# A change to a kernel

A Trainium2 kernel in raw Bass. Each change is traced through the code before it is run; then its result is given, and at the end why.

## The inputs

The reference program's inputs, by name, type and shape:

~~~text
x: float32 [64, 32, 128]
ctx_1024: float32 [64, 257, 128]
mask_Bx1xSxS2_ik1: int32 [64, 1, 32, 257]
L0_xattn_Wq: float32 [128, 128]
L0_xattn_bq: float32 [128]
L0_xattn_Wk: float32 [128, 128]
L0_xattn_bk: float32 [128]
L0_xattn_Wv: float32 [128, 128]
L0_xattn_bv: float32 [128]
L0_xattn_Wo: float32 [128, 128]
L0_xattn_bo: float32 [128]
L0_attn_Wqkv: float32 [128, 384]
L0_attn_bqkv: float32 [384]
L0_attn_W1p: float32 [128, 64]
L0_attn_W2p: float32 [128, 64]
L0_attn_plucker_scale: float32 [16]
L0_attn_Wout: float32 [128, 128]
L0_attn_bout: float32 [128]
L0_ffn_gate_w: float32 [8, 128]
L0_ffn_w13_weight: float32 [8, 512, 128]
L0_ffn_w2_weight: float32 [8, 128, 256]
L1_xattn_W_q: float32 [128, 128]
L1_xattn_b_q: float32 [128]
L1_xattn_W_k: float32 [128, 128]
L1_xattn_b_k: float32 [128]
L1_xattn_W_v: float32 [128, 128]
L1_xattn_b_v: float32 [128]
L1_xattn_W_o: float32 [128, 128]
L1_xattn_b_o: float32 [128]
L1_attn_W1: float32 [128, 384]
L1_attn_b1: float32 [384]
L1_attn_W2: float32 [128, 128]
L1_attn_b2: float32 [128]
L1_ffn_W_router: float32 [128, 8]
L1_ffn_b_router: float32 [8]
L1_ffn_W1: float32 [8, 128, 512]
L1_ffn_b1: float32 [8, 512]
L1_ffn_W2: float32 [8, 512, 128]
L1_ffn_b2: float32 [8, 128]
~~~

## The kernel

This version passes the check below. Parts that the changes do not touch are left out, as marked.

~~~python
from contextlib import ExitStack
import concourse.bass as bass
from concourse import mybir
F32 = mybir.dt.float32
I32 = mybir.dt.int32
ALU = mybir.AluOpType
ACT = mybir.ActivationFunctionType
X = mybir.AxisListType.X
B, S, SK, D = 64, 32, 257, 128
H, DH = 16, 8
GB = 4
NG = B // GB
J = 4
NGR = H // J
U = GB * NGR
KM = 256
E_N = 8
F0, F1 = 256, 512
EPS = 1e-5
BIG = 1e9
LOWEST = 3.0e38
STREAMS = 2
CONST = {}
_at = 0
for _n, _w in (("ident", 128), ("head_q", 4), ("head_qn", 4), ("quad", 4), ("fold", 32), ("causal0", 32),
               ("tril", 32), ("causal1", 32), ("order8", 128), ("order4", 32), ("tail_block", 512),
               ("jmat", 96), ("head_p", 4), ("group_p", 4), ("half", 1), ("mhalf", 1), ("eps", 1)):
    CONST[_n] = (_at, _at + _w)
    _at += _w
NCONST = _at
BCOL = {n: k for k, n in enumerate(("bq0", "bk0", "bv0", "bq1", "bk1", "bv1",
                                    "sq0", "sk0", "sv0", "sq1", "sk1", "sv1", "plucker"))}
NBCOL = len(BCOL) + 4 * E_N
BROW = {"o0": 0, "so0": 128, "o1": 256, "so1": 384, "router": 512}
NBROW = 520
def stream_steps(s):
    out = [("mask", s, 0, 0)]
    out += [("kproj", s, l, c) for l in range(2) for c in range(2)]
    out += [("vproj", s, 0, c) for c in range(4)]
    out += [("kvtail", s, 0, 0)]
    for l in range(2):
        out += [("ln", s, l, 0), ("lnT", s, l, 0), ("qproj", s, l, 0)]
        lead = 4
        for w in range(U // 2 + 3):
            if w < U // 2:
                out += [("scores", s, l, 2 * w), ("scores", s, l, 2 * w + 1)]
            if 1 <= w <= U // 2:
                out += [("ptrans", s, l, w - 1)]
            if 2 <= w <= U // 2 + 1:
                out += [("pv", s, l, w - 2)]
            if w == U // 2:
                out += [("tailT", s, l, 0)]
        out += [("tailV", s, l, 0), ("norm", s, l, 0), ("oT", s, l, 0), ("oproj", s, l, 0)]
        out += [("ln", s, l, 1), ("lnT", s, l, 1), ("qk", s, l, 0), ("vrep", s, l, 0)]
        if l == 0:
            out += [("lines", s, l, 0), ("linesT", s, l, 0), ("jlines", s, l, 0)]
        out += [("sscore", s, l, 0), ("sptrans", s, l, 0), ("spv", s, l, 0),
                ("norm", s, l, 1), ("oT", s, l, 1), ("oproj", s, l, 1)]
        out += [("ln", s, l, 2), ("lnT", s, l, 2), ("route", s, l, 0)]
        for e in range(E_N + 1):
            if e < E_N:
                out += [("up", s, l, e)]
            if e:
                out += [("down", s, l, e - 1)]
        if l == 1:
            out += [("wT", s, l, 0), ("wb2", s, l, 0)]
    out += [("store", s, 0, 0)]
    return out
FILLS = ("kproj", "vproj", "kvtail", "lnT", "qproj", "scores", "ptrans", "tailT", "oT", "oproj", "qk", "vrep",
         "lines", "linesT", "jlines", "sscore", "sptrans", "route", "up", "down", "wT", "wb2")
STEP_TIME = {"mask": 0.1, "kproj": 0.85, "vproj": 0.85, "kvtail": 0.4, "ln": 1.2, "lnT": 0.8, "qproj": 1.4,
             "scores": 0.45, "ptrans": 0.25, "pv": 0.45, "tailT": 0.6, "tailV": 0.5, "norm": 1.0, "oT": 1.0,
             "oproj": 0.8, "qk": 1.8, "vrep": 0.9, "lines": 3.0, "linesT": 1.0, "jlines": 1.0, "sscore": 4.0,
             "sptrans": 1.2, "spv": 0.9, "route": 3.0, "up": 0.9, "down": 0.3, "wT": 0.6, "wb2": 0.4, "store": 0.1}
LAG = 22.0
def build_order():
    timed = []
    for s in range(STREAMS):
        t = s * LAG
        for k, step in enumerate(stream_steps(s)):
            timed.append((t, s, k, step))
            t += STEP_TIME[step[0]]
    return [step for _, _, _, step in sorted(timed)]
WCOL = {}
_at = 0
for _n, _w in (("q0", 128), ("k0", 128), ("q1", 128), ("k1", 128), ("v01", 256), ("o0", 128), ("o1", 128),
# ... lines 87 to 90 left out
WSQ = _at
SETUP_LOADS = 5
EXPERT_LOADS = 4
def perceiver(nc, x_d, ctx_d, mask_d, wsq_d, w13_d, w2a_d, w1_d, w2b_d, const_d, bcol_d, brow_d, b2_d, out_d):
    order = build_order()
# ... lines 96 to 98 left out
    before = {}
    last = [None] * ring
    fills = [step for step in order if step[0] in FILLS]
    for n, step in enumerate(fills):
        bank_of[step] = n % ring
        before[step] = last[n % ring]
        last[n % ring] = step
    with ExitStack() as ctx:
        def sb(name, shape, dt=F32):
            return ctx.enter_context(nc.sbuf_tensor(name, shape, dt))
        def each(name, shape, dt=F32):
            return [sb(f"{name}{s}", shape, dt) for s in range(STREAMS)]
        def sem(name):
            return ctx.enter_context(nc.semaphore(name))
        def sems(name):
            return [sem(f"{name}{s}") for s in range(STREAMS)]
        bank = [ctx.enter_context(nc.psum_tensor(f"bank{k}", [128, 512], F32)) for k in range(ring)]
        attn_out = [ctx.enter_context(nc.psum_tensor(f"attn_out{s}", [128, 512], F32)) for s in range(STREAMS)]
        cst = sb("cst", [128, NCONST])
        bcol = sb("bcol", [128, NBCOL])
        brow = sb("brow", [128, NBROW])
# ... lines 120 to 126 left out
        def c(name, rows=128):
            a, b = CONST[name]
            return cst[0:rows, a:b]
        def w(name):
            a, b = WCOL[name]
            return wsq[:, a:b]
        def bc(name, rows=128):
            return bcol[0:rows, BCOL[name]:BCOL[name] + 1]
        ident = c("ident")
# ... lines 136 to 143 left out
        KT = each("KT", [128, 2, GB, SK])
        V = each("V", [128, 2 * GB, 2, 128])
# ... lines 146 to 151 left out
        xn = each("xn", [128, D])
        xnT = each("xnT", [128, D])
        qs = each("qs", [128, 256])
        BQ = each("BQ", [128, GB, J, S])
        P = each("P", [128, U, SK])
        def over_weights(s, k, rows, *shape):
            names = "a b c"[:2 * len(shape) - 1]
            sizes = dict(zip(names.split(), shape))
            return (P[s][0:rows, :, :].rearrange("p u k -> p (u k)")[:, 512 * k:512 * k + 512]
                    .rearrange(f"p ({names}) -> p {names}", **sizes))
        xnR = [over_weights(s, 0, 128, GB, NGR, S) for s in range(STREAMS)]
        KB = [over_weights(s, 1, 128, GB, NGR, S) for s in range(STREAMS)]
        VB = [over_weights(s, 2, 128, GB, NGR, 32) for s in range(STREAMS)]
        sS = [over_weights(s, 3, 128, U, S) for s in range(STREAMS)]
        sP = [over_weights(s, 4, 128, U, S) for s in range(STREAMS)]
        LQ = [over_weights(s, 5, 96, GB, J, S) for s in range(STREAMS)]
        LK = [over_weights(s, 6, 96, GB, NGR, S) for s in range(STREAMS)]
# ... lines 169 to 173 left out
        PT = each("PT", [128, 2, 512])
        tT = each("tT", [U, 128])
        On = each("On", [128, 512])
        OT = each("OT", [128, 128])
# ... lines 178 to 186 left out
        sc = each("sc", [128, E_N])
        sc2 = each("sc2", [128, E_N])
        col = each("col", [128, 4])
# ... lines 190 to 194 left out
        HT = PT
# ... lines 196 to 200 left out
        kT_done, v_done, kvtail_done, vtail_done = sems("kT_done"), sems("v_done"), sems("kvtail_done"), sems("vtail_done")
        stats_done, mean_done, eps_done, rstd_done = sems("stats_done"), sems("mean_done"), sems("eps_done"), sems("rstd_done")
        xn_done, xnT_done, xnR_done = sems("xn_done"), sems("xnT_done"), sems("xnR_done")
        q_done, qk_done, bq_done, kb_done, vb_done = sems("q_done"), sems("qk_done"), sems("bq_done"), sems("kb_done"), sems("vb_done")
        max_done, exp_done = sems("max_done"), sems("exp_done")
        pt_act, pt_vec, pv_done, tail_done = sems("pt_act"), sems("pt_vec"), sems("pv_done"), sems("tail_done")
        attn_done, rsum_done, wsel_done, on_done, oT_done = (
            sems("attn_done"), sems("rsum_done"), sems("wsel_done"), sems("on_done"), sems("oT_done"))
# ... lines 209 to 211 left out
        soft, sexp_done, spt_done = sems("softmax_step"), sems("sexp_done"), sems("spt_done")
        route_step, gate_exp, comb_done, comT_done = sems("route_step"), sems("gate_exp"), sems("comb_done"), sems("comT_done")
# ... lines 214 to 216 left out
        def at(i, l, n, k):
            return i * (2 * n) + (l * n + k)
        def wait(eng, semaphore, value):
            if not (isinstance(value, int) and value <= 0):
                eng.wait_ge(semaphore, value)
        def fill_count(step):
            n = fills.index(step)
            return n // ring + 1, (len(fills) - 1 - n % ring) // ring + 1
        def wait_full(eng, i, step):
            k, n = fill_count(step)
            eng.wait_ge(bank_full[bank_of[step]], i * n + k)
        def read(step):
            kind, s, l, m = step
            return {
                "kproj": (kT_done[s], 4, 2 * l + m + 1), "vproj": (v_done[s], 4, m + 1),
                "kvtail": (kvtail_done[s], 3, 3), "lnT": (xnT_done[s], 6, 3 * l + m + 1),
                "qproj": (q_done[s], 2, l + 1),
                "scores": (max_done[s], 2 * U, m + 1) if l == 0 else (exp_done[s], 2 * U, U + m + 1),
                "ptrans": (pt_act[s] if m % 2 else pt_vec[s], U // 2, l * U // 4 + m // 2 + 1),
                "tailT": (tail_done[s], 2, l + 1), "oT": (oT_done[s], 4, 2 * l + m + 1),
                "oproj": (x_done[s], 21, 10 * l + m + 1), "qk": (qk_done[s], 2, l + 1),
                "vrep": (vb_done[s], 2, l + 1), "lines": (p4_done[s], 1, 1), "linesT": (lT_done[s], 1, 1),
                "jlines": (lq_done[s], 2, 2), "sscore": (soft[s], 7, 1 + 3 * l),
                "sptrans": (spt_done[s], 2, l + 1), "route": (route_step[s], ROUTE_N, 1 + l * ROUTE_0),
                "up": ((h_vec[s], 12, m + 1) if l == 0 else (h_act[s], 4, m // 2 + 1) if m % 2 else
                       (h_vec[s], 12, 8 + m // 2 + 1)),
                "down": (x_done[s], 21, 10 * l + 3 + m), "wT": (comT_done[s], 1, 1), "wb2": (x_done[s], 21, 21),
            }[kind]
        def pt_ready(i, s, l, m):
            semaphore, n, k = read(("ptrans", s, l, m))
            return semaphore, i * n + k
        def wait_empty(eng, i, step):
            if before[step] is not None:
                semaphore, n, k = read(before[step])
                eng.wait_ge(semaphore, i * n + k)
            else:
                semaphore, n, k = read(last[bank_of[step]])
                wait(eng, semaphore, i * n)
        @block.sync
        def _(sp):
            for dst, src in ((cst[:, :], const_d), (bcol[:, :], bcol_d), (brow[:, :], brow_d), (wsq[:, :], wsq_d),
                             (b2[:, :], b2_d)):
                sp.dma_start(dst, src).then_inc(constants_in, 16)
            def load(i):
                for s in range(STREAMS):
                    wait(sp, xpb_done[s], i * 4)
                    sp.dma_start(xin[s][:, :], x_d[i * STREAMS + s]).then_inc(x_in[s], 16)
                    wait(sp, kvtail_done[s], i * 3)
                    wait(sp, v_done[s], i * 4)
                    wait(sp, kT_done[s], i * 4)
                    sp.dma_start(ctxT[s][:, :], ctx_d[i * STREAMS + s]).then_inc(ctx_in[s], 16)
                    wait(sp, max_done[s], i * (2 * U) - U)
                    for j in range(J):
                        sp.dma_start(maskb[s][32 * j:32 * j + 32, :, :],
                                     mask_d[i * STREAMS + s].rearrange("b q k -> q b k")).then_inc(mask_in[s], 16)
            load(0)
            for dst, src in ((w13[:, :, :], w13_d), (w2a[:, :, :, :], w2a_d), (w1[:, :, :], w1_d),
                             (w2b[:, :, :, :], w2b_d)):
                sp.dma_start(dst, src).then_inc(experts_in, 16)
            def store(i):
                for s in range(STREAMS):
                    sp.wait_ge(x_done[s], i * 21 + 21)
                    sp.dma_start(out_d[i * STREAMS + s], xs[s][:, :]).then_inc(x_out[s], 16)
            with sp.Fori(1, turns) as i:
                load(i)
                store(i - 1)
            store(turns - 1)
            for s in range(STREAMS):
                sp.wait_ge(x_out[s], turns * 16)
        @block.gpsimd
        def _(pool):
            pool.wait_ge(constants_in, 16 * SETUP_LOADS)
            nc.gpsimd.tensor_scalar(jscaled[:, :], c("jmat", 96), bc("plucker", 96), None,
                                    ALU.mult).then_inc(jscaled_done, 1)
            def taken():
                pool.sem_inc(pool_took, 1)
            def turn(i):
                for kind, s, l, m in order:
                    if kind == "mask":
                        pool.wait_ge(mask_in[s], i * 64 + 64)
                        taken()
                        nc.gpsimd.tensor_scalar(mbias[s], maskb[s][:, :, :], 0, BIG, ALU.is_equal,
                                                ALU.mult).then_inc(mask_bias[s], 1)
                    elif kind == "ln":
                        pool.wait_ge(mean_done[s], at(i, l, 3, m + 1))
                        nc.gpsimd.tensor_tensor(veps[s][:, :], mv[s][:, 1:2], c("eps"), ALU.add).then_inc(eps_done[s], 1)
                        pool.wait_ge(eps_done[s], at(i, l, 3, m + 1))
                        nc.gpsimd.tensor_tensor(rstd[s][:, :], veps[s][:, :], c("mhalf"),
                                                ALU.pow).then_inc(rstd_done[s], 1)
                        if m < 2:
                            src = xin[s] if (l, m) == (0, 0) else xs[s]
                            row = BROW[("o" if m == 0 else "so") + str(l)]
                            nc.gpsimd.tensor_tensor(xpb[s][:, :], src[:, :], brow[:, row:row + D],
                                                    ALU.add).then_inc(xpb_done[s], 1)
                    elif kind == "lnT" and m == 1:
                        pool.wait_ge(xnT_done[s], at(i, l, 3, 2))
                        taken()
                        nc.gpsimd.tensor_copy(xnR[s][:, :, :, :],
                                              xnT[s][:, :].rearrange("p (b s) -> p b s", b=GB).unsqueeze(2)
                                              .broadcast_to((128, GB, NGR, S))).then_inc(xnR_done[s], 1)
                    elif kind == "lines":
                        pool.wait_ge(p4_done[s], i + 1)
                        nc.gpsimd.tensor_tensor(pa[s][:, :], p4[s][:, 0, :], p4[s][:, 1, :],
                                                ALU.mult).then_inc(lines_step[s], 1)
                        nc.gpsimd.tensor_tensor(pb[s][:, :], p4[s][:, 2, :], p4[s][:, 3, :],
                                                ALU.mult).then_inc(lines_step[s], 1)
                        pool.wait_ge(lines_step[s], i * 6 + 2)
                        nc.gpsimd.tensor_tensor(ln6[s][:, :], pa[s][:, :], pb[s][:, :],
                                                ALU.subtract).then_inc(lines_step[s], 1)
                        pool.wait_ge(lines_step[s], i * 6 + 3)
                        nc.gpsimd.tensor_tensor(lsq[s][:, :], ln6[s][:, :], ln6[s][:, :],
                                                ALU.mult).then_inc(lines_step[s], 1)
                        pool.wait_ge(lss_done[s], i + 1)
                        nc.gpsimd.tensor_tensor(lnn[s][:, :], lss[s][:, :], c("half").broadcast_to((128, H)),
                                                ALU.pow).then_inc(lines_step[s], 1)
                        pool.wait_ge(lrn_done[s], i * 2 + 2)
                        nc.gpsimd.tensor_tensor(pa[s][:, :].rearrange("p (h c) -> p h c", c=6),
                                                ln6[s][:, :].rearrange("p (h c) -> p h c", c=6),
                                                lrn[s][:, :].unsqueeze(2).broadcast_to((128, H, 6)),
                                                ALU.mult).then_inc(lines_step[s], 1)
            turn(0)
            with pool.Fori(1, turns) as i:
                turn(i)
        @block.tensor
        def _(pe):
            pe.wait_ge(constants_in, 16 * SETUP_LOADS)
            pe.wait_ge(jscaled_done, 1)
            def turn(i):
                for step in order:
# ... lines 346 to 366 left out
                    elif kind == "lnT":
                        pe.wait_ge(xn_done[s], at(i, l, 3, m + 1))
                        nc.tensor.transpose(ps[:, 0:128], xn[s][:, :], ident).then_inc(full, 1)
                    elif kind == "qproj":
                        pe.wait_ge(xnT_done[s], at(i, l, 3, 1))
                        nc.tensor.matmul(ps[:, 0:128], w(f"q{l}"), xnT[s][:, :], start=True,
                                         stop=True).then_inc(full, 1)
                    elif kind == "scores":
                        b, g = divmod(m, NGR)
                        if m == 0:
                            pe.wait_ge(bq_done[s], at(i, l, 2, 1))
                            pe.wait_ge(kT_done[s], i * 4 + 4)
                            pe.wait_ge(kvtail_done[s], i * 3 + 3)
                        a = 32 * g
                        nc.tensor.matmul(ps[:, 0:SK], BQ[s][a:a + 32, b, :, :], KT[s][a:a + 32, l, b, :],
                                         start=True, stop=True).then_inc(full, 1)
                    elif kind == "ptrans":
                        pe.wait_ge(exp_done[s], at(i, l, U, 2 * m + 2))
# ... lines 385 to 435 left out
                    elif kind == "linesT":
                        pe.wait_ge(lines_step[s], i * 6 + 6)
                        nc.tensor.transpose(ps[0:96, 0:128], pa[s][:, :], ident).then_inc(full, 1)
                    elif kind == "jlines":
                        pe.wait_ge(lT_done[s], i + 1)
                        nc.tensor.matmul(ps[0:96, 0:128], jscaled[:, :], lT[s][:, :], start=True,
                                         stop=True).then_inc(full, 1)
                    elif kind == "sscore":
                        pe.wait_ge(bq_done[s], at(i, l, 2, 2))
                        pe.wait_ge(kb_done[s], at(i, l, 1, 1))
                        if l == 0:
                            pe.wait_ge(lq_done[s], i * 2 + 2)
# ... lines 448 to 468 left out
                    elif kind == "route":
                        pe.wait_ge(xnT_done[s], at(i, l, 3, 3))
                        nc.tensor.matmul(ps[:, 0:E_N], xnT[s][:, :], w(f"gate{l}"), start=True,
                                         stop=True).then_inc(full, 1)
                    elif kind == "up":
                        if isinstance(i, int) and m == 0:
                            pe.wait_ge(experts_in, 16 * EXPERT_LOADS)
                        wt = w13 if l == 0 else w1
                        for k in range(4):
# ... lines 478 to 482 left out
                        semaphore, n, k = read(("up", s, l, m))
# ... lines 484 to 499 left out
        def _(act):
            act.wait_ge(constants_in, 16 * SETUP_LOADS)
            def turn(i):
                for step in order:
# ... lines 504 to 506 left out
                    if kind == "kproj":
                        wait_full(act, i, step)
                        nc.scalar.activation(KT[s][:, l, 2 * m:2 * m + 2, 0:KM],
                                             ps[:, :].rearrange("p (b k) -> p b k", b=2), ACT.Identity,
                                             bias=bc(f"bk{l}")).then_inc(kT_done[s], 1)
                    elif kind == "lnT":
                        wait_full(act, i, step)
                        nc.scalar.copy(xnT[s][:, :], ps[:, 0:128]).then_inc(xnT_done[s], 1)
                    elif kind == "qproj":
                        wait_full(act, i, step)
                        nc.scalar.activation(qs[s][:, 0:128], ps[:, 0:128], ACT.Identity,
                                             bias=bc(f"bq{l}")).then_inc(q_done[s], 1)
                    elif kind == "scores":
                        act.wait_ge(max_done[s], at(i, l, U, m + 1))
                        if l == 0:
                            nc.scalar.activation(P[s][:, m, :], P[s][:, m, :], ACT.Exp, bias=nmax[s][:, m:m + 1],
# ... lines 523 to 583 left out
        def _(dve):
            dve.wait_ge(constants_in, 16 * SETUP_LOADS)
            def taken():
                dve.sem_inc(dve_took, 1)
            def ranks(i, s, start, src, n, const):
                a = src.unsqueeze(1).broadcast_to((128, n, n))
                b = src.unsqueeze(2).broadcast_to((128, n, n))
                cm = cmp8[s][:, 0:n, :, 0:n]
                nc.vector.tensor_tensor(cm[:, :, 0, :], a, b, ALU.is_ge)
                nc.vector.tensor_tensor(cm[:, :, 1, :], a, b, ALU.is_gt).then_inc(route_step[s], 1)
                dve.wait_ge(route_step[s], start + 1)
                nc.vector.tensor_tensor(cm, cm, c(const).rearrange("p (e a f) -> p e a f", e=n, a=2),
                                        ALU.mult).then_inc(route_step[s], 1)
                dve.wait_ge(route_step[s], start + 2)
                nc.vector.tensor_reduce(rank[s][:, 0:n], cm, mybir.AxisListType.XY, ALU.add).then_inc(route_step[s], 1)
                dve.wait_ge(route_step[s], start + 3)
            def turn(i):
                for step in order:
# ... lines 602 to 636 left out
                    elif kind == "lnT":
                        src = xin[s] if (l, m) == (0, 0) else xs[s]
                        dve.wait_ge(rstd_done[s], at(i, l, 3, m + 1))
                        nc.vector.tensor_scalar(xn[s][:, :], src[:, :], mv[s][:, 0:1], rstd[s][:, 0:1], ALU.subtract,
                                                ALU.mult).then_inc(xn_done[s], 1)
                    elif kind == "qproj" or kind == "qk":
                        cross = kind == "qproj"
                        dve.wait_ge(*((q_done[s], at(i, l, 1, 1)) if cross else (qk_done[s], at(i, l, 1, 1))))
                        hq = c("head_qn" if cross and l == 0 else "head_q")
                        nc.vector.tensor_tensor(
                            BQ[s][:, :, :, :],
                            qs[s][:, 0:128].rearrange("p (b s) -> p b s", b=GB).unsqueeze(2).broadcast_to((128, GB, J, S)),
                            hq.unsqueeze(1).unsqueeze(3).broadcast_to((128, GB, J, S)),
                            ALU.mult).then_inc(bq_done[s], 1)
                        if not cross:
                            nc.vector.tensor_tensor(
                                KB[s][:, :, :, :],
                                qs[s][:, 128:256].rearrange("p (b s) -> p b s", b=GB).unsqueeze(2)
                                .broadcast_to((128, GB, NGR, S)),
                                c("quad").unsqueeze(1).unsqueeze(3).broadcast_to((128, GB, NGR, S)),
                                ALU.mult).then_inc(kb_done[s], 1)
                    elif kind == "scores":
                        wait_full(dve, i, step)
                        if l == 0:
# ... lines 661 to 695 left out
                    elif kind == "oproj":
                        wait_full(dve, i, step)
                        dve.wait_ge(xpb_done[s], at(i, l, 2, m + 1))
                        if (l, m) == (0, 0):
                            wait(dve, x_out[s], i * 16)
                        nc.vector.tensor_tensor(xs[s][:, :], ps[:, 0:128], xpb[s][:, :], ALU.add).then_inc(x_done[s], 1)
                    elif kind == "vrep":
                        wait_full(dve, i, step)
                        nc.vector.tensor_tensor(VB[s][:, :, :, :], ps[:, :].rearrange("p (b g f) -> p b g f", b=GB, g=NGR),
                                                c("quad").unsqueeze(1).unsqueeze(3).broadcast_to((128, GB, NGR, 32)),
                                                ALU.mult).then_inc(vb_done[s], 1)
                    elif kind == "lines":
                        dve.wait_ge(lines_step[s], i * 6 + 4)
                        nc.vector.tensor_reduce(lss[s][:, :], lsq[s][:, :].rearrange("p (h c) -> p h c", c=6), X,
                                                ALU.add).then_inc(lss_done[s], 1)
                        dve.wait_ge(lines_step[s], i * 6 + 5)
                        nc.vector.tensor_scalar(lnn[s][:, :], lnn[s][:, :], 1e-12, None, ALU.max).then_inc(lrn_done[s], 1)
                        dve.wait_ge(lrn_done[s], i * 2 + 1)
                        nc.vector.reciprocal(lrn[s][:, :], lnn[s][:, :]).then_inc(lrn_done[s], 1)
# ... lines 715 to 751 left out
                    elif kind == "route":
                        wait_full(dve, i, step)
                        base = i * ROUTE_N + l * ROUTE_0
                        if l == 0:
                            nc.vector.tensor_reduce(col[s][:, 0:1], ps[:, 0:E_N], X, ALU.max,
                                                    negate=True).then_inc(route_step[s], 1)
                            dve.wait_ge(gate_exp[s], at(i, l, 1, 1))
                            nc.vector.tensor_reduce(col[s][:, 1:2], sc2[s][:, :], X, ALU.add).then_inc(route_step[s], 1)
                            dve.wait_ge(route_step[s], base + 2)
                            nc.vector.reciprocal(col[s][:, 2:3], col[s][:, 1:2]).then_inc(route_step[s], 1)
                            dve.wait_ge(route_step[s], base + 3)
                            nc.vector.tensor_scalar(sc[s][:, :], sc2[s][:, :], col[s][:, 2:3], None,
                                                    ALU.mult).then_inc(route_step[s], 1)
                            dve.wait_ge(route_step[s], base + 4)
                            nc.vector.tensor_reduce(gs[s][:, :], sc[s][:, :].rearrange("p (g e) -> p g e", e=2), X,
                                                    ALU.max).then_inc(route_step[s], 1)
# ... lines 768 to 772 left out
                            nc.vector.tensor_tensor(sc[s][:, :].rearrange("p (g e) -> p g e", e=2),
                                                    sc[s][:, :].rearrange("p (g e) -> p g e", e=2),
                                                    gs[s][:, :].unsqueeze(2).broadcast_to((128, 4, 2)),
                                                    ALU.mult).then_inc(route_step[s], 1)
                            dve.wait_ge(route_step[s], base + 10)
                            ranks(i, s, base + 10, sc[s][:, :], E_N, "order8")
                            nxt = base + 13
                            weights = sc[s]
                        else:
                            nc.vector.tensor_tensor(sc[s][:, :], ps[:, 0:E_N],
                                                    brow[:, BROW["router"]:BROW["router"] + E_N],
                                                    ALU.add).then_inc(route_step[s], 1)
                            dve.wait_ge(route_step[s], base + 1)
                            nc.vector.tensor_reduce(col[s][:, 0:1], sc[s][:, :], X, ALU.max,
                                                    negate=True).then_inc(route_step[s], 1)
                            ranks(i, s, base + 2, sc[s][:, :], E_N, "order8")
                            dve.wait_ge(gate_exp[s], at(i, l, 1, 1))
                            nxt = base + 5
                            weights = sc2[s]
# ... lines 792 to 837 left out
ROUTE_0, ROUTE_N = 17, 17 + 9
def constants():
    import numpy as np
    k = np.zeros((128, NCONST), np.float32)
    p = np.arange(128)
    def put(name, value):
        a, b = CONST[name]
        value = np.asarray(value, np.float32)
        k[0:value.shape[0], a:b] = value.reshape(value.shape[0], -1)
    put("ident", np.eye(128))
    own = ((p % 32)[:, None] // DH == np.arange(J)) / np.sqrt(np.float32(DH))
    put("head_q", own)
    put("head_qn", -own)
    put("quad", p[:, None] // 32 == np.arange(4))
    put("fold", p[:, None] % 32 == np.arange(32))
    tril = (np.arange(S)[None, :] <= (p % 32)[:, None]).astype(np.float32)
# ... lines 854 to 870 left out
def kernel(**inputs):
# ... lines 872 to 895 left out
    brow = np.broadcast_to(np.concatenate([a["L0_xattn_bo"], a["L0_attn_bout"], a["L1_xattn_b_o"], a["L1_attn_b2"],
                                           a["L1_ffn_b_router"]])[None, :], (128, NBROW))
# ... lines 898 to 912 left out
    aps = [nc.dram_tensor(f"{n}_in", v.shape, mybir.dt.from_np(v.dtype), kind="ExternalInput").ap() for n, v in arrays.items()]
    out = nc.dram_tensor("out", (NG, GB * S, D), F32, kind="ExternalOutput").ap()
# ... lines 915 to 918 left out
~~~

## The check

Each version is built for the chip and then run in the instruction-level simulator with its race detector on. The run must end, and the outputs must be finite and agree with the reference within bounds. A version can fail by a data race, a semaphore race, a deadlock, NaN or inf, wrong values, a read of memory that it has not written, or a refusal by the build. The simulator fills memory that was never written with NaN and refuses most reads of bytes that still belong to an earlier tile. The race detector takes semaphore waits and drains, with what follows from them, as order. Queue order serves between TensorE's matmuls and transposes, except in the row-tile case below; on another engine it does not order a compute instruction's write after an earlier compute instruction's read, whatever the distance. It also counts as data races, when nothing orders them, two engines on one PSUM bank and 32-partition quadrant, reads included; two matmuls from different row tiles of one tiling mode into one bank and quadrant; and two Pool instructions in which different Q7 cores both read or both write the same 16 partitions, the cores being counted from each operand's start partition. A wait on an engine's compute instruction covers its earlier compute instructions. Most reads of SBUF or PSUM bytes last written under another tensor's name are refused, padding included.

## Change 1, to the kernel above

~~~diff
--- before.py
+++ after.py
@@ -22,7 +22,7 @@
 STREAMS = 2
 CONST = {}
 _at = 0
-for _n, _w in (("ident", 128), ("head_q", 4), ("head_qn", 4), ("quad", 4), ("fold", 32), ("causal0", 32),
+for _n, _w in (("ident", 128), ("head_q", 4), ("head_x0", 16), ("head_x1", 16), ("quad", 4), ("fold", 32), ("causal0", 32),
                ("tril", 32), ("causal1", 32), ("order8", 128), ("order4", 32), ("tail_block", 512),
                ("jmat", 96), ("head_p", 4), ("group_p", 4), ("half", 1), ("mhalf", 1), ("eps", 1)):
     CONST[_n] = (_at, _at + _w)
@@ -33,54 +33,128 @@
 NBCOL = len(BCOL) + 4 * E_N
 BROW = {"o0": 0, "so0": 128, "o1": 256, "so1": 384, "router": 512}
 NBROW = 520
+def step_parts(kind, l, m):
+    return {
+        "mask": (("pool", 1.9), ("dve", 1.2)), "kproj": (("pe", .86), ("act", .6)), "vproj": (("pe", .86), ("dve", .65)),
+        "kvtail": (("pe", .4), ("dve", 1.7)), "ln": (("dve", .4), ("pool", 1.1)),
+        "lnT": (("dve", .3), ("pe", .11), ("act", .2 if m != 1 else .8)),
+        "qproj": (("pe", .22), ("act", .3)), "bq": (("pool", .95),), "scores": (("pe", .43), ("dve", .42), ("act", .5)),
+        "ptrans": (("pe", .43), ("act", .5) if m % 2 else ("dve", .65)), "pv": (("pe", .86),),
+        "tailT": (("pe", .11), ("act", .2)), "tailV": (("pe", .86),),
+        "norm": (("dve", .95 if m == 0 else 1.6),), "oT": (("pe", .43), ("act", .3)),
+        "oproj": (("pe", .22), ("dve", .25)), "qk": (("pe", .43), ("act", .55), ("dve", 1.3)),
+        "vrep": (("pe", .86), ("dve", .65)), "lines": (("pe", .65), ("act", .4), ("pool", 1.5)),
+        "linesN": (("dve", .2), ("pool", 3.0)), "linesU": (("dve", .3), ("pool", .35)),
+        "linesT": (("pe", .11), ("act", .2), ("dve", .65)), "jlines": (("pe", .22), ("dve", .65)),
+        "sscore": (("pe", .86 * (2 - l)), ("dve", 1.9 + .6 * l), ("act", .55)), "sptrans": (("pe", .43), ("act", .5)),
+        "spv": (("pe", .86),), "route": (("pe", .11), ("dve", .2), ("act", .1)), "pick": (("dve", 2.0 - l),),
+        "up": ((("pe", .86), ("act", .4), ("dve", .8)) if l == 0 else
+               (("pe", .86), ("act", 1.0)) if m % 2 else (("pe", .86), ("dve", 1.05))),
+        "down": (("pe", .43 * (l + 1)), ("dve", .3)), "wT": (("pe", .11), ("act", .2)),
+        "wb2": (("pe", .22), ("dve", .25)),
+    }[kind]
 def stream_steps(s):
-    out = [("mask", s, 0, 0)]
-    out += [("kproj", s, l, c) for l in range(2) for c in range(2)]
-    out += [("vproj", s, 0, c) for c in range(4)]
-    out += [("kvtail", s, 0, 0)]
+    needs = {}
+    def add(step, *after):
+        needs[(step[0], s, *step[1:])] = [(x[0], s, *x[1:]) for x in after]
+    add(("mask", 0, 0))
+    last = None
     for l in range(2):
-        out += [("ln", s, l, 0), ("lnT", s, l, 0), ("qproj", s, l, 0)]
-        lead = 4
-        for w in range(U // 2 + 3):
-            if w < U // 2:
-                out += [("scores", s, l, 2 * w), ("scores", s, l, 2 * w + 1)]
-            if 1 <= w <= U // 2:
-                out += [("ptrans", s, l, w - 1)]
-            if 2 <= w <= U // 2 + 1:
-                out += [("pv", s, l, w - 2)]
-            if w == U // 2:
-                out += [("tailT", s, l, 0)]
-        out += [("tailV", s, l, 0), ("norm", s, l, 0), ("oT", s, l, 0), ("oproj", s, l, 0)]
-        out += [("ln", s, l, 1), ("lnT", s, l, 1), ("qk", s, l, 0), ("vrep", s, l, 0)]
+        for m in range(2):
+            add(("kproj", l, m), *([last] if last else []))
+            last = ("kproj", l, m)
+    for m in range(4):
+        add(("vproj", 0, m), *([("vproj", 0, m - 1)] if m else []))
+    add(("kvtail", 0, 0))
+    for l in range(2):
+        add(("ln", l, 0), *([("down", 0, E_N - 1)] if l else []))
+        add(("lnT", l, 0), ("ln", l, 0))
+        add(("qproj", l, 0), ("lnT", l, 0))
+        for b in range(GB):
+            add(("bq", l, b), ("bq", l, b - 1) if b else ("qproj", l, 0),
+                *([("scores", l, NGR * (b - 1) - 1)] if b > 1 else []))
+        for u in range(U):
+            add(("scores", l, u), ("bq", l, u // NGR), *([("scores", l, u - 1)] if u else
+                                    [("kproj", l, 1), ("kvtail", 0, 0), ("mask", 0, 0)]))
+        for w in range(U // 2):
+            add(("ptrans", l, w), ("scores", l, 2 * w + 1), *([("ptrans", l, w - 1)] if w else []),
+                *([("pv", l, w - 2)] if w > 1 else []))
+            add(("pv", l, w), ("ptrans", l, w), *([("pv", l, w - 1)] if w else [("vproj", 0, 3)]))
+        add(("tailT", l, 0), ("scores", l, U - 1))
+        add(("tailV", l, 0), ("tailT", l, 0), ("pv", l, U // 2 - 1))
+        for m in range(2):
+            add(("norm", l, m), ("tailV", l, 0) if m == 0 else ("spv", l, 0))
+            add(("oT", l, m), ("norm", l, m))
+            add(("oproj", l, m), ("oT", l, m))
+            add(("ln", l, m + 1), ("oproj", l, m))
+            add(("lnT", l, m + 1), ("ln", l, m + 1))
+        add(("qk", l, 0), ("lnT", l, 1))
+        add(("vrep", l, 0), ("lnT", l, 1))
         if l == 0:
-            out += [("lines", s, l, 0), ("linesT", s, l, 0), ("jlines", s, l, 0)]
-        out += [("sscore", s, l, 0), ("sptrans", s, l, 0), ("spv", s, l, 0),
-                ("norm", s, l, 1), ("oT", s, l, 1), ("oproj", s, l, 1)]
-        out += [("ln", s, l, 2), ("lnT", s, l, 2), ("route", s, l, 0)]
-        for e in range(E_N + 1):
-            if e < E_N:
-                out += [("up", s, l, e)]
-            if e:
-                out += [("down", s, l, e - 1)]
-        if l == 1:
-            out += [("wT", s, l, 0), ("wb2", s, l, 0)]
-    out += [("store", s, 0, 0)]
-    return out
+            for step, before in (("lines", "lnT"), ("linesN", "lines"), ("linesU", "linesN"), ("linesT", "linesU"),
+                                 ("jlines", "linesT")):
+                add((step, 0, 0), (before, 0, 1 if before == "lnT" else 0))
+        add(("sscore", l, 0), ("qk", l, 0), *([("jlines", 0, 0)] if l == 0 else []))
+        add(("sptrans", l, 0), ("sscore", l, 0))
+        add(("spv", l, 0), ("sptrans", l, 0), ("vrep", l, 0))
+        add(("route", l, 0), ("lnT", l, 2))
+        add(("pick", l, 0), ("route", l, 0))
+        for e in range(E_N):
+            add(("up", l, e), *([("up", l, e - 1)] if e else [("lnT", l, 2)]), *([("down", l, e - 2)] if e > 1 else []))
+            add(("down", l, e), ("up", l, e), *([("down", l, e - 1)] if e else [("pick", l, 0)]))
+    add(("wT", 1, 0), ("pick", 1, 0))
+    add(("wb2", 1, 0), ("wT", 1, 0), ("down", 1, E_N - 1))
+    return needs
 FILLS = ("kproj", "vproj", "kvtail", "lnT", "qproj", "scores", "ptrans", "tailT", "oT", "oproj", "qk", "vrep",
          "lines", "linesT", "jlines", "sscore", "sptrans", "route", "up", "down", "wT", "wb2")
-STEP_TIME = {"mask": 0.1, "kproj": 0.85, "vproj": 0.85, "kvtail": 0.4, "ln": 1.2, "lnT": 0.8, "qproj": 1.4,
-             "scores": 0.45, "ptrans": 0.25, "pv": 0.45, "tailT": 0.6, "tailV": 0.5, "norm": 1.0, "oT": 1.0,
-             "oproj": 0.8, "qk": 1.8, "vrep": 0.9, "lines": 3.0, "linesT": 1.0, "jlines": 1.0, "sscore": 4.0,
-             "sptrans": 1.2, "spv": 0.9, "route": 3.0, "up": 0.9, "down": 0.3, "wT": 0.6, "wb2": 0.4, "store": 0.1}
-LAG = 22.0
+LAG = 5.0
+HOP = 0.08
 def build_order():
-    timed = []
+    needs = {}
     for s in range(STREAMS):
-        t = s * LAG
-        for k, step in enumerate(stream_steps(s)):
-            timed.append((t, s, k, step))
-            t += STEP_TIME[step[0]]
-    return [step for _, _, _, step in sorted(timed)]
+        needs |= stream_steps(s)
+    took = {x: sum(t + HOP for _, t in step_parts(x[0], x[2], x[3])) for x in needs}
+    behind = {}
+    follow = {x: [] for x in needs}
+    for x, before in needs.items():
+        for y in before:
+            follow[y].append(x)
+    def chain(x):
+        if x not in behind:
+            behind[x] = took[x] + max((chain(y) for y in follow[x]), default=0.0)
+        return behind[x]
+    free_from = {"pe": 0.0, "dve": 0.0, "act": 0.0, "pool": 0.0}
+    ends, read, order = {}, [], []
+    while len(order) < len(needs):
+        best = None
+        for x, before in needs.items():
+            if x in ends or any(y not in ends for y in before):
+                continue
+            t = max([ends[y] for y in before], default=0.0)
+            parts = step_parts(x[0], x[2], x[3])
+            start = max(t, free_from[parts[0][0]])
+            if parts[0][0] != "pe" and "pe" in dict(parts):
+                start = max(start + parts[0][1], free_from["pe"])
+            if x[0] in FILLS and len(read) >= 8 - STREAMS:
+                start = max(start, read[-(8 - STREAMS)])
+            late = max(start, free_from["pe"])
+            key = (late - free_from["pe"] > SLACK and late, -(chain(x) - LAG * x[1]), x[1], late)
+            if best is None or key < best[0]:
+                best = (key, x, t)
+        _, x, t = best
+        for engine, dur in step_parts(x[0], x[2], x[3]):
+            t = max(t, free_from[engine])
+            if engine == "pe" and x[0] in FILLS and len(read) >= 8 - STREAMS:
+                t = max(t, read[-(8 - STREAMS)])
+            t += dur
+            free_from[engine] = t
+            t += HOP
+        ends[x] = t
+        if x[0] in FILLS:
+            read.append(t)
+        order.append(x)
+    return order
+SLACK = 0.1
 WCOL = {}
 _at = 0
 for _n, _w in (("q0", 128), ("k0", 128), ("q1", 128), ("k1", 128), ("v01", 256), ("o0", 128), ("o1", 128),
@@ -152,7 +226,8 @@
         xn = each("xn", [128, D])
         xnT = each("xnT", [128, D])
         qs = each("qs", [128, 256])
-        BQ = each("BQ", [128, GB, J, S])
+        BX = each("BX", [128, 2, H, S])
+        BQ = [t[:, 0, :, :].rearrange("p (b j) s -> p b j s", b=GB) for t in BX]
         P = each("P", [128, U, SK])
         def over_weights(s, k, rows, *shape):
             names = "a b c"[:2 * len(shape) - 1]
@@ -202,6 +277,7 @@
         stats_done, mean_done, eps_done, rstd_done = sems("stats_done"), sems("mean_done"), sems("eps_done"), sems("rstd_done")
         xn_done, xnT_done, xnR_done = sems("xn_done"), sems("xnT_done"), sems("xnR_done")
         q_done, qk_done, bq_done, kb_done, vb_done = sems("q_done"), sems("qk_done"), sems("bq_done"), sems("kb_done"), sems("vb_done")
+        bx_done = sems("bx_done")
         max_done, exp_done = sems("max_done"), sems("exp_done")
         pt_act, pt_vec, pv_done, tail_done = sems("pt_act"), sems("pt_vec"), sems("pv_done"), sems("tail_done")
         attn_done, rsum_done, wsel_done, on_done, oT_done = (
@@ -229,7 +305,7 @@
             kind, s, l, m = step
             return {
                 "kproj": (kT_done[s], 4, 2 * l + m + 1), "vproj": (v_done[s], 4, m + 1),
-                "kvtail": (kvtail_done[s], 3, 3), "lnT": (xnT_done[s], 6, 3 * l + m + 1),
+                "kvtail": (kvtail_done[s], 3, 3), "lnT": (xnT_done[s], 6, 3 * l + m + 1) if m != 1 else (xnR_done[s], 2, l + 1),
                 "qproj": (q_done[s], 2, l + 1),
                 "scores": (max_done[s], 2 * U, m + 1) if l == 0 else (exp_done[s], 2 * U, U + m + 1),
                 "ptrans": (pt_act[s] if m % 2 else pt_vec[s], U // 2, l * U // 4 + m // 2 + 1),
@@ -237,7 +313,7 @@
                 "oproj": (x_done[s], 21, 10 * l + m + 1), "qk": (qk_done[s], 2, l + 1),
                 "vrep": (vb_done[s], 2, l + 1), "lines": (p4_done[s], 1, 1), "linesT": (lT_done[s], 1, 1),
                 "jlines": (lq_done[s], 2, 2), "sscore": (soft[s], 7, 1 + 3 * l),
-                "sptrans": (spt_done[s], 2, l + 1), "route": (route_step[s], ROUTE_N, 1 + l * ROUTE_0),
+                "sptrans": (spt_done[s], 2, l + 1), "route": (gate_exp[s], 2, l + 1),
                 "up": ((h_vec[s], 12, m + 1) if l == 0 else (h_act[s], 4, m // 2 + 1) if m % 2 else
                        (h_vec[s], 12, 8 + m // 2 + 1)),
                 "down": (x_done[s], 21, 10 * l + 3 + m), "wT": (comT_done[s], 1, 1), "wb2": (x_done[s], 21, 21),
@@ -251,7 +327,7 @@
                 eng.wait_ge(semaphore, i * n + k)
             else:
                 semaphore, n, k = read(last[bank_of[step]])
-                wait(eng, semaphore, i * n)
+                wait(eng, semaphore, i * n - (n - k))
         @block.sync
         def _(sp):
             for dst, src in ((cst[:, :], const_d), (bcol[:, :], bcol_d), (brow[:, :], brow_d), (wsq[:, :], wsq_d),
@@ -308,12 +384,13 @@
                             row = BROW[("o" if m == 0 else "so") + str(l)]
                             nc.gpsimd.tensor_tensor(xpb[s][:, :], src[:, :], brow[:, row:row + D],
                                                     ALU.add).then_inc(xpb_done[s], 1)
-                    elif kind == "lnT" and m == 1:
-                        pool.wait_ge(xnT_done[s], at(i, l, 3, 2))
-                        taken()
-                        nc.gpsimd.tensor_copy(xnR[s][:, :, :, :],
-                                              xnT[s][:, :].rearrange("p (b s) -> p b s", b=GB).unsqueeze(2)
-                                              .broadcast_to((128, GB, NGR, S))).then_inc(xnR_done[s], 1)
+                    elif kind == "bq":
+                        pool.wait_ge(q_done[s], at(i, l, 1, 1))
+                        if m > 1:
+                            pool.wait_ge(max_done[s], at(i, l, U, NGR * (m - 1)))
+                        nc.gpsimd.tensor_tensor(
+                            BX[s][:, m % 2, :, :], qs[s][:, 32 * m:32 * m + 32].unsqueeze(1).broadcast_to((128, H, S)),
+                            c(f"head_x{l}").unsqueeze(2).broadcast_to((128, H, S)), ALU.mult).then_inc(bx_done[s], 1)
                     elif kind == "lines":
                         pool.wait_ge(p4_done[s], i + 1)
                         nc.gpsimd.tensor_tensor(pa[s][:, :], p4[s][:, 0, :], p4[s][:, 1, :],
@@ -326,9 +403,11 @@
                         pool.wait_ge(lines_step[s], i * 6 + 3)
                         nc.gpsimd.tensor_tensor(lsq[s][:, :], ln6[s][:, :], ln6[s][:, :],
                                                 ALU.mult).then_inc(lines_step[s], 1)
+                    elif kind == "linesN":
                         pool.wait_ge(lss_done[s], i + 1)
                         nc.gpsimd.tensor_tensor(lnn[s][:, :], lss[s][:, :], c("half").broadcast_to((128, H)),
                                                 ALU.pow).then_inc(lines_step[s], 1)
+                    elif kind == "linesU":
                         pool.wait_ge(lrn_done[s], i * 2 + 2)
                         nc.gpsimd.tensor_tensor(pa[s][:, :].rearrange("p (h c) -> p h c", c=6),
                                                 ln6[s][:, :].rearrange("p (h c) -> p h c", c=6),
@@ -374,11 +453,11 @@
                     elif kind == "scores":
                         b, g = divmod(m, NGR)
                         if m == 0:
-                            pe.wait_ge(bq_done[s], at(i, l, 2, 1))
-                            pe.wait_ge(kT_done[s], i * 4 + 4)
+                            pe.wait_ge(kT_done[s], i * 4 + 2 * l + 2)
                             pe.wait_ge(kvtail_done[s], i * 3 + 3)
-                        a = 32 * g
-                        nc.tensor.matmul(ps[:, 0:SK], BQ[s][a:a + 32, b, :, :], KT[s][a:a + 32, l, b, :],
+                        if g == 0:
+                            pe.wait_ge(bx_done[s], at(i, l, GB, b + 1))
+                        nc.tensor.matmul(ps[:, 0:SK], BX[s][:, b % 2, J * g:J * g + J, :], KT[s][:, l, b, :],
                                          start=True, stop=True).then_inc(full, 1)
                     elif kind == "ptrans":
                         pe.wait_ge(exp_done[s], at(i, l, U, 2 * m + 2))
@@ -441,7 +520,7 @@
                         nc.tensor.matmul(ps[0:96, 0:128], jscaled[:, :], lT[s][:, :], start=True,
                                          stop=True).then_inc(full, 1)
                     elif kind == "sscore":
-                        pe.wait_ge(bq_done[s], at(i, l, 2, 2))
+                        pe.wait_ge(bq_done[s], at(i, l, 1, 1))
                         pe.wait_ge(kb_done[s], at(i, l, 1, 1))
                         if l == 0:
                             pe.wait_ge(lq_done[s], i * 2 + 2)
@@ -471,6 +550,8 @@
                         nc.tensor.matmul(ps[:, 0:E_N], xnT[s][:, :], w(f"gate{l}"), start=True,
                                          stop=True).then_inc(full, 1)
                     elif kind == "up":
+                        if m == 0:
+                            pe.wait_ge(xnT_done[s], at(i, l, 3, 3))
                         if isinstance(i, int) and m == 0:
                             pe.wait_ge(experts_in, 16 * EXPERT_LOADS)
                         wt = w13 if l == 0 else w1
@@ -512,6 +593,9 @@
                     elif kind == "lnT":
                         wait_full(act, i, step)
                         nc.scalar.copy(xnT[s][:, :], ps[:, 0:128]).then_inc(xnT_done[s], 1)
+                        if m == 1:
+                            nc.scalar.copy(xnR[s], ps[:, 0:128].rearrange("p (b s) -> p b s", b=GB).unsqueeze(2)
+                                           .broadcast_to((128, GB, NGR, S))).then_inc(xnR_done[s], 1)
                     elif kind == "qproj":
                         wait_full(act, i, step)
                         nc.scalar.activation(qs[s][:, 0:128], ps[:, 0:128], ACT.Identity,
@@ -639,22 +723,19 @@
                         dve.wait_ge(rstd_done[s], at(i, l, 3, m + 1))
                         nc.vector.tensor_scalar(xn[s][:, :], src[:, :], mv[s][:, 0:1], rstd[s][:, 0:1], ALU.subtract,
                                                 ALU.mult).then_inc(xn_done[s], 1)
-                    elif kind == "qproj" or kind == "qk":
-                        cross = kind == "qproj"
-                        dve.wait_ge(*((q_done[s], at(i, l, 1, 1)) if cross else (qk_done[s], at(i, l, 1, 1))))
-                        hq = c("head_qn" if cross and l == 0 else "head_q")
+                    elif kind == "qk":
+                        dve.wait_ge(qk_done[s], at(i, l, 1, 1))
                         nc.vector.tensor_tensor(
-                            BQ[s][:, :, :, :],
+                            BQ[s],
                             qs[s][:, 0:128].rearrange("p (b s) -> p b s", b=GB).unsqueeze(2).broadcast_to((128, GB, J, S)),
-                            hq.unsqueeze(1).unsqueeze(3).broadcast_to((128, GB, J, S)),
+                            c("head_q").unsqueeze(1).unsqueeze(3).broadcast_to((128, GB, J, S)),
                             ALU.mult).then_inc(bq_done[s], 1)
-                        if not cross:
-                            nc.vector.tensor_tensor(
-                                KB[s][:, :, :, :],
-                                qs[s][:, 128:256].rearrange("p (b s) -> p b s", b=GB).unsqueeze(2)
-                                .broadcast_to((128, GB, NGR, S)),
-                                c("quad").unsqueeze(1).unsqueeze(3).broadcast_to((128, GB, NGR, S)),
-                                ALU.mult).then_inc(kb_done[s], 1)
+                        nc.vector.tensor_tensor(
+                            KB[s],
+                            qs[s][:, 128:256].rearrange("p (b s) -> p b s", b=GB).unsqueeze(2)
+                            .broadcast_to((128, GB, NGR, S)),
+                            c("quad").unsqueeze(1).unsqueeze(3).broadcast_to((128, GB, NGR, S)),
+                            ALU.mult).then_inc(kb_done[s], 1)
                     elif kind == "scores":
                         wait_full(dve, i, step)
                         if l == 0:
@@ -704,10 +785,11 @@
                         nc.vector.tensor_tensor(VB[s][:, :, :, :], ps[:, :].rearrange("p (b g f) -> p b g f", b=GB, g=NGR),
                                                 c("quad").unsqueeze(1).unsqueeze(3).broadcast_to((128, GB, NGR, 32)),
                                                 ALU.mult).then_inc(vb_done[s], 1)
-                    elif kind == "lines":
+                    elif kind == "linesN":
                         dve.wait_ge(lines_step[s], i * 6 + 4)
                         nc.vector.tensor_reduce(lss[s][:, :], lsq[s][:, :].rearrange("p (h c) -> p h c", c=6), X,
                                                 ALU.add).then_inc(lss_done[s], 1)
+                    elif kind == "linesU":
                         dve.wait_ge(lines_step[s], i * 6 + 5)
                         nc.vector.tensor_scalar(lnn[s][:, :], lnn[s][:, :], 1e-12, None, ALU.max).then_inc(lrn_done[s], 1)
                         dve.wait_ge(lrn_done[s], i * 2 + 1)
@@ -755,6 +837,16 @@
                         if l == 0:
                             nc.vector.tensor_reduce(col[s][:, 0:1], ps[:, 0:E_N], X, ALU.max,
                                                     negate=True).then_inc(route_step[s], 1)
+                        else:
+                            nc.vector.tensor_tensor(sc[s][:, :], ps[:, 0:E_N],
+                                                    brow[:, BROW["router"]:BROW["router"] + E_N],
+                                                    ALU.add).then_inc(route_step[s], 1)
+                            dve.wait_ge(route_step[s], base + 1)
+                            nc.vector.tensor_reduce(col[s][:, 0:1], sc[s][:, :], X, ALU.max,
+                                                    negate=True).then_inc(route_step[s], 1)
+                    elif kind == "pick":
+                        base = i * ROUTE_N + l * ROUTE_0
+                        if l == 0:
                             dve.wait_ge(gate_exp[s], at(i, l, 1, 1))
                             nc.vector.tensor_reduce(col[s][:, 1:2], sc2[s][:, :], X, ALU.add).then_inc(route_step[s], 1)
                             dve.wait_ge(route_step[s], base + 2)
@@ -779,12 +871,6 @@
                             nxt = base + 13
                             weights = sc[s]
                         else:
-                            nc.vector.tensor_tensor(sc[s][:, :], ps[:, 0:E_N],
-                                                    brow[:, BROW["router"]:BROW["router"] + E_N],
-                                                    ALU.add).then_inc(route_step[s], 1)
-                            dve.wait_ge(route_step[s], base + 1)
-                            nc.vector.tensor_reduce(col[s][:, 0:1], sc[s][:, :], X, ALU.max,
-                                                    negate=True).then_inc(route_step[s], 1)
                             ranks(i, s, base + 2, sc[s][:, :], E_N, "order8")
                             dve.wait_ge(gate_exp[s], at(i, l, 1, 1))
                             nxt = base + 5
@@ -847,7 +933,9 @@
     put("ident", np.eye(128))
     own = ((p % 32)[:, None] // DH == np.arange(J)) / np.sqrt(np.float32(DH))
     put("head_q", own)
-    put("head_qn", -own)
+    whole = (p[:, None] // DH == np.arange(H)) / np.sqrt(np.float32(DH))
+    put("head_x0", -whole)
+    put("head_x1", whole)
     put("quad", p[:, None] // 32 == np.arange(4))
     put("fold", p[:, None] % 32 == np.arange(32))
     tril = (np.arange(S)[None, :] <= (p % 32)[:, None]).astype(np.float32)
~~~

### Trace

1. Hunks in order.
 - CONST: `head_qn` (4) becomes `head_x0`, `head_x1` (16 each).
 - `stream_steps` becomes a dependency table; a list scheduler replaces fixed times; new kinds `bq`, `linesN`, `linesU`, `pick`; `store` goes.
 - `BQ` becomes a view of slot 0 of `BX [128,2,16,32]`; new `bx_done`.
 - `read`: lnT m=1 now ends at `xnR_done`, route at `gate_exp`; `wait_empty` uses `i*n-(n-k)`.
 - Pool: xnR copy and its `taken()` go; `bq` and the lines split arrive.
 - PE: scores contract over 128 partitions with new waits; sscore counts `bq_done` once per layer; up gains an xnT wait.
 - ACT: xnR copy from PSUM. DVE: qproj branch goes, lines and route split. Constants put.

2. Values. `whole` is 1/sqrt(8) where p//8 == h. For g=2, columns `J*g:J*g+J` are heads 8..11, nonzero only on partitions 64..95. The old matmul used partitions 64..95 with heads j=0..3 of that quadrant. The added rows are zeros times KT, which kproj writes on all 128 partitions for columns 0..255. PE still waits `kvtail_done` 3 before scores. Sign: layer 0 used `head_qn`, now `-whole`; layer 1 positive. Shapes are M=4*32=128 and N=257, under one bank. The values match.

3. `bq` counts. `bx_done` rises 4 per layer, 8 per turn; `at(i,l,GB,b+1)` is 1..4 for l=0, 5..8 for l=1, and 9 for turn 1's first. PE waits at g==0 for each b. `bq_done` is now incremented once per layer: `at(i,l,1,1)` gives 1, 2, then 3 in turn 1. Both agree.

4. Can Pool overwrite a BX slot still being read? For m=2, slot 0, Pool waits `max_done` >= 4, i.e. score 3 reduced by DVE. That reduction waited for the PE fill, so b=0's four matmuls are finished. For m=3 the count is 8, covering b=1. For m=0,1 the wait is `q_done`, set by ACT after the qproj matmul; PE's earlier matmuls, including the last scores b=2,3 and the previous sscore, precede that. DVE's `BQ` write in slot 0 came before sscore through `bq_done`, so write after write follows too.

5. DVE at qk writes `BQ`: it waits `qk_done`, behind PE's qk, which follows all 16 scores of that layer. Those in turn waited for every Pool write. Does ACT's qk write to `qs` meet Pool's late reads? The b=3 read is covered by `bx_done` 4, awaited by PE before score 12. The same name `BX` covers both views.

6. xnR. ACT's new copy reads `ps[:,0:128]` after `wait_full` and writes `xnR`, P's first 512 words. ACT may read PSUM and write SBUF. P's users are finished: lnT m=1 follows ptrans, tailT, pv and oproj on PE. `xnR_done` is 1 per layer as before, so PE's waits on it keep their values. The bank is released at `xnR_done` l+1, which also covers the xnT copy before it on ACT. Pool no longer reads xnT, so xnT loses a reader only.

7. `taken()` is removed at lnT. Any wait on `pool_took` would be in lines left out; the printed lines have none.

8. `wait_empty`. The first fill of a bank in turn i must see turn i-1's last reader: (i-1)*n+k = i*n-(n-k). For x_done with n=21, k=10 in turn 1 this is 10. For i=0 the value is at most 0 and skipped. A last reader with k=n gives the old value. The reordered tail therefore needs no end-of-turn count.

9. Route bank. For l=0 DVE does the max, ACT then increments `gate_exp`; for l=1 DVE adds, waits base+1, reduces to base+2. `pick` takes up at base+2 for both layers: l=0 expects the sum to be increment 2; l=1 `ranks(... base+2 ...)` expects base+3 next. The counts continue unbroken even with up steps between. Could `gate_exp` wait for something in `pick`? Its maximum input is already produced in route, so no cycle there.

10. Order of the schedule. Every compute engine walks one `order`, which is topological. scores l waits `kT_done` 2l+2; kproj is chained 00,01,10,11, so the count names the right tiles, and the table requires kproj(l,1). pv(0) requires vproj 3. ptrans w requires pv w-2; up e requires down e-2, keeping PT and HT at two slots. `bq` 2 requires score 3. In linesN Pool waits DVE's `lss_done`, and DVE waits `lines_step` 4 from the earlier `lines`; linesU waits step 5 from linesN, then Pool waits `lrn_done` 2. No wait points forward.

11. Does reordering strip a wait that an earlier step used to carry? First picks, stream 0: ln (chain longest), then kproj(0,0). At PE time 0.86 kproj(0,1) is ready only at 1.62, so kvtail comes next, before vproj. kproj(0,0) has the longer chain than kvtail and vproj from equal starts, so a ctx wait in its hidden branch would still come first. Up may precede route, and the added `xnT_done` at(i,l,3,3) serves it.

12. In layer 0 `lines` has the longer chain (through linesN, linesU, linesT, jlines), so it can go ahead of qk, reversing the old order. Whether its PE branch waits for xnT itself stands in lines left out. The same holds for vrep's `xnR_done`. The printed lines show no fault.

13. Loads. SP's load(i) waits only on turn i-1 totals: xpb 4, kvtail 3, v 4, kT 4, max_done 16 of 32. store(i-1) follows, and DVE's `x_out` wait i*16 needs just that. No cycle with the new order. mbias is rewritten by Pool in turn i after Pool's earlier `mean_done` waits of layer 1, which cover the DVE mask reads.

14. Pool operands. `bq` has [128,16,32] output and two broadcast inputs, all in SBUF from partition 0, so the Q7 cores keep the same 16 partitions; no PSUM, which the Trainium skill's GPSIMD page forbids for this engine. The lines rewrites of pa, lnn, lrn each follow a wait through the other engine. SBUF grows by 4 KiB for BX plus 112 bytes of constants (28 words net); the total cannot be formed.

15. Weighing. Nothing printed fails. The riskiest new access is Pool's overwrite of a BX slot, closed by `pool.wait_ge(max_done[s], at(i, l, U, NGR * (m - 1)))`. The residual risk is a hidden PE branch such as `lines` leaning on a wait now later, which would be a data race. A pass is forecast.

Verdict before the run: it passes the check (chance of passing: 70 in 100).

### Result

The version passed the check.

## Why change 1 passed

A near version failed with a data race:

~~~text
RaceCondition: Single-core race (core 0)
WRITE(xnT0) without proper synchronization with prior op READ(xnT0) which is PE instruction #266, but this WRITE is only synchronized with PE instructions through #258.
Prior Instruction I-915 :  PE Matmult out=[dt.float32@bank5_set+384:[[512, 128], [1, 128]]] in=[dt.float32@xnT0_set:[[128, 128], [1, 128]], dt.float32@w13_set+384:[[4096, 128], [1, 128]]] start_tensor_calc=True stop_tensor_calc=True tile_size=(128, 128) tile_position=(0, 0)  update:S[bank_full5]++1
Current Instruction I-3232 : ACT TensorCopy wait:S[bank_full3]>=16 out=[dt.float32@xnT0_set:[[128, 128], [1, 128]]] in=[dt.float32@bank3_set:[[512, 128], [1, 128]]]  update:S[xnT_done0]++1
~~~

From that version to this one:

~~~diff
--- before.py
+++ after.py
@@ -108,5 +108,5 @@
 FILLS = ("kproj", "vproj", "kvtail", "lnT", "qproj", "scores", "ptrans", "tailT", "oT", "oproj", "qk", "vrep",
          "lines", "linesT", "jlines", "sscore", "sptrans", "route", "up", "down", "wT", "wb2")
-LAG = 15.0
+LAG = 5.0
 HOP = 0.08
 def build_order():
@@ -551,4 +551,6 @@
                                          stop=True).then_inc(full, 1)
                     elif kind == "up":
+                        if m == 0:
+                            pe.wait_ge(xnT_done[s], at(i, l, 3, 3))
                         if isinstance(i, int) and m == 0:
                             pe.wait_ge(experts_in, 16 * EXPERT_LOADS)
~~~

The easiest place to break was the first `up` of a layer. The old order put `route` before `up`, so `pe.wait_ge(xnT_done[s], at(i, l, 3, 3))` in `route` also covered the expert matmuls behind it on PE. The new table makes `up` 0 depend only on `("lnT", l, 2)`, so `up` may come first. A place in `order` is no wait: ACT copies `xnT` after PE's transpose, and PE would run on without it.

This version repeats the wait under `if m == 0:` in `up`, with value 3 for layer 0 of turn 0. Later `up` steps follow it on PE.

The near version lacked it and had `LAG = 15.0`. Its message names PE #266 reading `xnT0` with `w13_set+384`, the last 128-column part of expert 0, and an ACT copy into `xnT0` ordered only behind PE through #258. #258 is likely the `lnT` transpose and the copy likely the one those matmuls needed. The rule, a write must be ordered after an earlier read on another engine, comes from the check and the message. `LAG` only moves steps; LAG 5.0 without the wait was not run. On a chip the matmuls could take old `xnT` (not run).

The trace in hindsight. The forecast was right. Step 11 decided it: "Up may precede route, and the added `xnT_done` at(i,l,3,3) serves it", though in one line, and step 15 ranked the BX overwrite as riskier. Step 9 is false in "`pick` takes up at base+2 for both layers": in layer 0 `route` leaves base+1 and `pick` adds base+2; in layer 1 `route` leaves base+2 and the first increment in `pick` is base+3. The counts still join. Steps 7 and 12 rested on left-out lines; the pass settles for the checker that no hidden `lines` or `vrep` read raced, and that no wait on `pool_took` hung.

To carry over. When a reorder lets a step run ahead of one whose wait it relied on, look for that wait in the moved step itself or in a step ahead of it on the same engine; in raw Bass, an entry in the kernel's own dependency table orders the issue but adds no semaphore wait.
